# A change to a kernel

A Trainium2 kernel in Tile for eight cores. Each change is traced through the code before it is run; then its result is given, and at the end why.

## The inputs

From the reference program:

~~~python
kernel_name = 'mk_decoder_postln_d1_seqx_r4_80c8ec'
~~~

The reference program's inputs, by name, type and shape, before any split over the cores:

~~~text
x: bfloat16 [2, 512, 1024]
ctx_4096: bfloat16 [2, 1024, 1024]
L0_attn_Wq: bfloat16 [1024, 32, 32]
L0_attn_bq: bfloat16 [32, 32]
L0_attn_Wk: bfloat16 [1024, 32, 8]
L0_attn_bk: bfloat16 [32, 8]
L0_attn_Wv: bfloat16 [1024, 32, 8]
L0_attn_bv: bfloat16 [32, 8]
L0_xattn_x1_scale: bfloat16 [1]
L0_xattn_x1_zp: bfloat16 [1]
L0_xattn_x2_scale: bfloat16 [1]
L0_xattn_x2_zp: bfloat16 [1]
L0_ffn_gate_w: bfloat16 [1024, 8]
L0_ffn_up_w: bfloat16 [1024, 2048]
L0_ffn_down_w: bfloat16 [2048, 1024]
L0_ffn_fc1_w: bfloat16 [1024, 512]
L0_ffn_fc2_w: bfloat16 [512, 1024]
L0_ffn_expert_w: bfloat16 [512, 512]
L0_ffn_ln_gamma: bfloat16 [1024]
L0_ffn_ln_beta: bfloat16 [1024]
~~~

## The kernel

This version passes the check below.

~~~python
import concourse.bass as bass
import concourse.tile as tile
from concourse import mybir
from concourse.libnrt import PhysicalAddress, get_dma_mask_from_physical, logical_to_physical_core_id
from concourse.masks import make_identity
BF = mybir.dt.bfloat16
F32 = mybir.dt.float32
F16 = mybir.dt.float16
ACT = mybir.ActivationFunctionType
ALU = mybir.AluOpType
AX = mybir.AxisListType
EPS = 1e-5
QD = (64, 64, 128)
def input_shard_spec():
    return {
        "x": ("core_a", ("core_b", "hbm"), None),
        "ctx_4096": ("core_a", ("core_b", "hbm"), None),
        "L0_attn_Wq": (("core_b", "hbm"), None, None),
    }
def chip(arm):
    rank = arm.logical % 8
    phys = [logical_to_physical_core_id(arm.logical - rank + r, arm.node_id_4, trn_type="TRN2") for r in range(8)]
    return rank, arm.pa.phys, phys
def send(cc, arm, dst, src, sem, done):
    rank, me, phys = chip(arm)
    mask = get_dma_mask_from_physical(me, me)
    dsts = [bass.Dst(dst, write_sem=sem.sem)]
    for r in (rank ^ 2, rank ^ 3, rank ^ 1):
        pa = PhysicalAddress.from_phys(phys[r])
        assert get_dma_mask_from_physical(me, phys[r]) == mask
        dsts.append(bass.Dst(dst, rid=pa.rid, pnc=pa.pnc, write_sem=sem.sem))
    cc.remote_dma_fused([bass.RemoteDMATransfer(dma_engine_mask=mask, srcs=[src], dsts=dsts)], local_sem=done)
    return bin(mask).count("1")
def kernel(tc: tile.TileContext, ins: dict, outs: list) -> None:
    nc = tc.nc
    pid = nc.partition_id()
    with (
        nc.allow_low_precision("bf16 activations"),
        tc.sbuf_pool(name="w", bufs=1) as wp,
        tc.sbuf_pool(name="p", bufs=2) as pp,
        tc.psum_pool(name="ps", bufs=1) as ps,
    ):
        gath = wp.tile([128, 8, 2, 512], BF, name="gath")
        wqs = [wp.tile([128, 8, n], BF, name="wqs%d" % i) for i, n in enumerate(QD)]
        c16 = [wp.tile([128, 4, 1026], F16, name="c16_%d" % i) for i in range(2)]
        order = (1, 2, 3, 4, 5, 6, 7)
        halves = {1: (7, 8), 2: (0, 1), 3: (2, 3)}
        o_d = outs[0].rearrange("b s n -> (b s) n")
        with tc.collective(replica_groups=[list(range(8))], shared_outs=[gath[:]] + [t[:] for t in wqs + c16], sems=16) as cc:
            with tc.manual_schedule():
                fin = body(tc, nc, cc, ins, wp, pp, ps, wqs, c16)
            for arm in tc.SwitchCoreId([mybir.EngineType.Pool], n=256):
                rank, me, phys = chip(arm)
                cc.wait_inc(cc.sems[9], 16, block_collective=True)
                def put(to, slot, src, sem):
                    pa = PhysicalAddress.from_phys(phys[to])
                    mask = get_dma_mask_from_physical(me, phys[to])
                    cc.remote_dma(slot, src, remote_sem=cc.sems[sem], pid=pa.pnc, routing_id=pa.rid, dma_engine_mask=mask)
                def got(frm, slot, sem):
                    n = bin(get_dma_mask_from_physical(phys[frm], me)).count("1")
                    cc.wait_inc(cc.sems[sem], n, acquire=[slot])
                whole = {4: 4, 5: 5, 6: 15, 7: 6}
                if rank == 0:
                    for r in order:
                        if r in halves:
                            for h in (1, 0):
                                got(r, gath[:, r, h, :], halves[r][1 - h])
                        else:
                            got(5 if r == 7 else r, gath[:, r, :, :], whole[r])
                elif rank in halves:
                    for h in (1, 0):
                        put(0, gath[:, rank, h, :], fin[:, h], halves[rank][1 - h])
                elif rank == 7:
                    put(5, gath[:, 7, :, :], fin, 6)
                else:
                    put(0, gath[:, rank, :, :], fin, whole[rank])
                    if rank == 5:
                        got(7, gath[:, 7, :, :], 6)
                        put(0, gath[:, 7, :, :], gath[:, 7, :, :], 6)
        o_h = o_d.rearrange("t (h n) -> t h n", h=2)
        with tc.If(pid == 0):
            for r, n, h in ((0, 1, 1), (0, 1, 0), (1, 1, 1), (1, 1, 0), (2, 2, 1), (4, 1, None), (2, 1, 0), (5, 1, None), (3, 1, 0), (6, 1, None), (7, 1, None)):
                to = o_h[128 * r:128 * r + 128 * n].rearrange("(r p) h n -> p r h n", p=128)
                src = gath[:, r:r + n] if r else fin.rearrange("p (r h) n -> p r h n", r=1)
                if h is not None:
                    to, src = to[:, :, h, :], src[:, :, h, :]
                nc.sync.dma_start(out=to, in_=src)
def body(tc, nc, cc, ins, wp, pp, ps, wqs, c16):
    pe, dve, act, pool, sp = nc.tensor, nc.vector, nc.scalar, nc.gpsimd, nc.sync
    def W(shape, dt, name):
        return wp.tile(shape, dt, name=name)
    def small(n, name, dt=F32):
        return wp.tile([128, n], dt, name=name)
    def bank(tag, shape=(128, 512), dt=F32, name=None):
        return ps.tile(list(shape), dt, name=name or "ps_" + tag, tag=tag, bufs={"A": 2, "S": 2, "M": 2}.get(tag, 1))
    xs = W([128, 1024], BF, "xs")
    wq = W([128, 2, 1024], BF, "wq")
    wq_mine = [W([128, 2, n], BF, "wq_mine%d" % i) for i, n in enumerate(QD)]
    wk = W([128, 8, 256], BF, "wk")
    wv = W([128, 8, 256], BF, "wv")
    cx = W([128, 2, 1024], BF, "cx")
    cq = W([128, 2, 1026], F16, "cq")
    fc1 = W([128, 8, 512], BF, "fc1")
    gate = W([128, 8, 8], BF, "gate")
    up = W([128, 8, 2048], BF, "up")
    ew = W([128, 4, 512], BF, "ew")
    down = W([128, 16, 1024], BF, "down")
    fc2 = W([128, 4, 1024], BF, "fc2")
    rows = W([128, 1536], BF, "rows")
    sc = W([128, 4], BF, "sc")
    warm = W([128, 128], BF, "warm")
    ident = W([128, 128], BF, "ident")
    make_identity(nc, ident[:])
    dve.memset(warm[:], 0.0)
    row0 = W([128, 128], BF, "row0")
    dve.memset(row0[:], 0.0)
    dve.memset(row0[0:1, :], 1.0)
    dve.memset(rows[:, 0:1536], 0.0)
    ident16 = W([128, 128], F16, "ident16")
    ones = W([128, 128], BF, "ones")
    pool.memset(ones[:], 1.0)
    eps = W([128, 1], F32, "eps")
    dve.memset(eps[:], EPS)
    dve.tensor_copy(ident16[:], ident[:])
    act.preload_act_table_set("natural_log_exp_and_others")
    for i, n in enumerate(("L0_xattn_x1_scale", "L0_xattn_x1_zp", "L0_xattn_x2_scale", "L0_xattn_x2_zp")):
        (act if i < 2 else pool).dma_start(out=sc[:, i:i + 1], in_=ins[n][:].partition_broadcast(128))
    def row(name, at, n):
        src = ins[name]
        src = src.rearrange("(o d) h -> o (d h)", o=1) if len(src.shape) == 2 else src.rearrange("(o n) -> o n", o=1)
        sp.dma_start(out=rows[0:1, at:at + n], in_=src)
    kt = lambda w: w.rearrange("(k p) n -> p k n", p=128)
    kv = lambda w: w.rearrange("(k p) d g -> p k (d g)", p=128)
    for i in range(2):
        sp.dma_start(out=wq[:, i, :], in_=kv(ins["L0_attn_Wq"])[:, i, :])
    sp.dma_start(out=xs[:], in_=ins["x"][0])
    for i in range(2):
        sp.dma_start(out=wk[:, 4 * i:4 * i + 4, :], in_=kv(ins["L0_attn_Wk"])[:, 4 * i:4 * i + 4, :])
    row("L0_attn_bk", 1024, 256)
    row("L0_attn_bq", 0, 1024)
    junk = bank("A", name="junk")
    for _ in range(20):
        pe.matmul(junk[:, 0:128], lhsT=warm[:], rhs=warm[:], start=True, stop=True)
    wq4 = [wq[:, i, :].rearrange("p (c r) -> p c r", r=4) for i in range(2)]
    wsum = [bank("S", (128, 2, 64), name="wsum"), bank("S", (128, 192), name="wsum")]
    for i in range(2):
        for r in range(4):
            pe.matmul(wsum[0][:, i, :], lhsT=ident[:], rhs=wq4[i][:, 0:64, r], start=(r == 0), stop=(r == 3))
        if i == 0:
            for _ in range(5):
                pe.matmul(junk[:, 0:128], lhsT=warm[:], rhs=warm[:], start=True, stop=True)
    act.copy(wq_mine[0][:], wsum[0][:])
    for r in range(4):
        pe.matmul(wsum[1][:], lhsT=ident[:], rhs=wq4[1][:, 64:256, r], start=(r == 0), stop=(r == 3))
    for i, c in ((1, 0), (2, 64)):
        n = QD[i]
        act.copy(wq_mine[i][:, 1, :], wsum[1][:, c:c + n])
        dve.tensor_reduce(wq_mine[i][:, 0, :], wq4[0][:, 64 + c:64 + c + n, :], axis=AX.X, op=ALU.add)
    dve.tensor_copy(wv[0:1, 0, 0:1], wq_mine[1][0:1, 1, 0:1])
    for arm in tc.SwitchCoreId([mybir.EngineType.Pool], n=256):
        rank = arm.logical % 8
        for i in range(3):
            slot = wqs[i][:, 2 * (rank % 4):2 * (rank % 4) + 2, :]
            n = send(cc, arm, slot, wq_mine[i][:], cc.sems[12 + i], cc.sems[9])
            cc.wait_inc(cc.sems[9], n, acquire_for_writing=[wq_mine[i][:]])
    for i in range(3):
        cc.wait_inc(cc.sems[12 + i], 64, acquire=[wqs[i][:]])
    def filler(n, tile_):
        for _ in range(n):
            pe.matmul(tile_, lhsT=warm[:], rhs=warm[:], start=True, stop=True)
    def transposed(src, dt, idn, name, evac):
        t = W([128, 8, 128], dt, "t_" + name)
        for h in range(2):
            tp = bank("TV"[h], (128, 4, 128), dt, "tp_" + name)
            for k in range(4):
                pe.transpose(tp[:, k, :], src[:, 512 * h + 128 * k:512 * h + 128 * k + 128], idn[:])
            evac(h, t[:, 4 * h:4 * h + 4, :], tp[:])
        return t
    def copy2(h, o, i):
        if h == 0:
            dve.tensor_copy(o, i)
        else:
            act.copy(o, i)
    xT = transposed(xs, BF, ident, "x", copy2)
    xr = small(256, "xr")
    xs4 = xs[:].rearrange("p (c r) -> p c r", r=4)
    dve.tensor_reduce(xr[:, 0:128], xs4[:, 0:128, :], axis=AX.X, op=ALU.add)
    pool.tensor_tensor(out=xr[:, 128:256], in0=xs4[:, 128:256, 0], in1=xs4[:, 128:256, 1], op=ALU.add)
    for r in (2, 3):
        pool.tensor_tensor(out=xr[:, 128:256], in0=xr[:, 128:256], in1=xs4[:, 128:256, r], op=ALU.add)
    scf = small(4, "scf")
    dve.tensor_copy(scf[:], sc[:])
    rs = small(4, "rs")
    dve.reciprocal(rs[:], scf[:])
    offs = small(4, "offs")
    dve.tensor_scalar(out=offs[:], in0=scf[:], scalar1=1024.0, scalar2=None, op0=ALU.add)
    noff = small(1, "noff")
    act.activation(noff[:], offs[:, 1:2], ACT.Copy, scale=-1.0)
    noff2 = small(1, "noff2")
    act.activation(noff2[:], offs[:, 3:4], ACT.Copy, scale=-1.0)
    lnrs = small(1, "lnrs")
    act.activation(lnrs[:], rs[:, 0:1], ACT.Ln)
    sp.dma_start(out=wv[:], in_=kv(ins["L0_attn_Wv"]))
    row("L0_attn_bv", 1280, 256)
    sp.dma_start(out=cx[:], in_=kt(ins["ctx_4096"][0]))
    sp.dma_start(out=fc1[:], in_=kt(ins["L0_ffn_fc1_w"]))
    sp.dma_start(out=gate[:], in_=kt(ins["L0_ffn_gate_w"]))
    up_d = kt(ins["L0_ffn_up_w"])
    k_sb = W([128, 32, 8], BF, "k_sb")
    q_sb = W([128, 32, 8], BF, "q_sb")
    v_sb = W([128, 8, 32], BF, "v_sb")
    bq4 = rows[:, 0:1024].rearrange("p (c r) -> p r c", r=4)
    def kv_proj(w, b, tag):
        t = bank(tag, (128, 256), name="kv_ps")
        for k in range(8):
            pe.matmul(t[:], lhsT=xT[:, k, :], rhs=w[:, k, :], start=(k == 0), stop=False)
        pe.matmul(t[:], lhsT=row0[:], rhs=rows[:, b:b + 256], start=False, stop=True)
        return t
    filler(4, junk[:, 0:128])
    t = kv_proj(wk, 1024, "M")
    dve.tensor_copy(k_sb[:].rearrange("p e g -> p (e g)"), t[:])
    q_ps = [bank("A", (128, 64), name="q_ps"), bank("S", (128, 64), name="q_ps"), bank("S", (128, 128), name="q_ps")]
    parts = [slice(0, 64), slice(64, 128), slice(128, 256)]
    for i in range(3):
        for r in range(4):
            pe.matmul(q_ps[i][:], lhsT=row0[:], rhs=bq4[:, r, parts[i]], start=(r == 0), stop=False)
        for k in range(8):
            pe.matmul(q_ps[i][:], lhsT=xT[:, k, :], rhs=wqs[i][:, k, :], start=False, stop=(k == 7))
        act.copy(q_sb[:].rearrange("p d g -> p (d g)")[:, parts[i]], q_ps[i][:])
    s1 = small(5, "s1")
    s2 = small(5, "s2")
    sq = wk[:, 0:4, :].rearrange("p a b -> p (a b)")
    act.activation(sq, xs[:], ACT.Copy, scale=1 / 1024.0, accum_out=s1[:, 0:1])
    act.activation(sq, xs[:], ACT.Square, scale=1 / 32.0, accum_out=s2[:, 0:1])
    y1 = [bank("M", name="y1") for _ in range(2)]
    for h in range(2):
        pe.matmul(y1[h][:], lhsT=ident[:], rhs=xs[:, 512 * h:512 * h + 512], start=True, stop=True)
    DV = GV = 6
    p1s, ss, p2s, avs = {}, {}, {}, {}
    def P1(q, dv=DV):
        p1s[q] = p1 = pp.tile([128, 8, 32, 8], BF, name="p1", tag="p1", bufs=3)
        for eng, lo, hi in ((dve, 0, dv), (pool, dv, 8)):
            n = hi - lo
            eng.tensor_tensor(
                out=p1[:, lo:hi],
                in0=q_sb[:, 8 * q + lo:8 * q + hi, None, :].broadcast_to([128, n, 32, 8]),
                in1=k_sb[:, None, :, :].broadcast_to([128, n, 32, 8]),
                op=ALU.mult,
            )
    def S(q, mid=None):
        ss[q] = s = bank("S", (128, 8, 32), name="s")
        for g in range(8):
            if g == 4 and mid:
                mid()
            pe.matmul(s[:].rearrange("p d e -> p (d e)"), lhsT=ident[:], rhs=p1s[q][:, :, :, g].rearrange("p d e -> p (d e)"), start=(g == 0), stop=(g == 7))
    nms = {}
    def NM(q):
        nms[q] = nm = pp.tile([128, 8], BF, name="nm", tag="nm")
        dve.tensor_reduce(nm[:], ss[q][:], axis=AX.X, op=ALU.max, negate=True)
    def MX(q):
        s = ss[q]
        pe.matmul(s[:], lhsT=ident[:], rhs=nms[q][:, :, None].broadcast_to([128, 8, 32]), start=False, stop=True, skip_group_check=True)
    def EX(q):
        p2s[q] = p2 = pp.tile([128, 9, 8, 32], BF, name="p2", tag="p2", bufs=3)
        act.activation(p2[:, 8], ss[q][:], ACT.Exp, scale=float(1.0 / 32 ** 0.5))
    def P2(q, parts=1):
        p2 = p2s[q]
        w = 32 // parts
        for c in range(parts):
            es = slice(w * c, w * c + w)
            for eng, lo, hi in ((pool, GV, 8), (dve, 0, GV)):
                n = hi - lo
                eng.tensor_tensor(
                    out=p2[:, lo:hi, :, es],
                    in0=p2[:, 8:9, :, es].broadcast_to([128, n, 8, w]),
                    in1=v_sb[:, lo:hi, None, es].broadcast_to([128, n, 8, w]),
                    op=ALU.mult,
                )
    def AV(q, mid=None, at=12):
        avs[q] = av = bank("VT"[q % 2], (128, 8, 9), name="av")
        for e in range(32):
            if e == at and mid:
                mid()
            pe.matmul(av[:], lhsT=ident[:], rhs=p2s[q][:, :, :, e].rearrange("p g d -> p d g"), start=(e == 0), stop=(e == 31))
    ats = {}
    sa = small(4, "sa")
    def AT1(q):
        av = avs[q]
        rc = pp.tile([128, 8], F32, name="rc", tag="rc")
        dve.reciprocal(rc[:], av[:, :, 8])
        ats[q] = at = pp.tile([128, 8, 8], BF, name="at", tag="at")
        dve.scalar_tensor_tensor(
            out=at[:], in0=av[:, :, 0:8], scalar=1.0, in1=rc[:, :, None].broadcast_to([128, 8, 8]),
            op0=ALU.mult, op1=ALU.mult, accum_out=sa[:, q:q + 1],
        )
    def MO(q):
        at = ats[q]
        atf = at[:].rearrange("p d g -> p (d g)")
        wt = pp.tile([128, 64], F32, name="wt", tag="wt")
        dve.scalar_tensor_tensor(out=wt[:], in0=xr[:, 64 * q:64 * q + 64], scalar=0.5, in1=atf, op0=ALU.mult, op1=ALU.add)
        dve.scalar_tensor_tensor(out=s1[:, q + 1:q + 2], in0=sa[:, q:q + 1], scalar=4 / 1024.0, in1=s1[:, q:q + 1], op0=ALU.mult, op1=ALU.add)
        wj = pp.tile([128, 64], F32, name="wj", tag="wj")
        dve.tensor_tensor_reduce(
            out=wj[:], in0=atf, in1=wt[:], scale=4 / 1024.0, scalar=s2[:, q:q + 1],
            op0=ALU.mult, op1=ALU.add, accum_out=s2[:, q + 1:q + 2],
        )
    def AT2(q):
        at = ats[q]
        h, c = q // 2, 256 * (q % 2)
        pe.matmul(
            y1[h][:, c:c + 256], lhsT=ident[:],
            rhs=at[:].rearrange("p d g -> p (d g)")[:, :, None].broadcast_to([128, 64, 4]),
            start=False, stop=True, skip_group_check=True,
        )
    csum = small(2, "csum")
    def CC(k):
        dve.tensor_scalar(out=cx[:, k, :], in0=cx[:, k, :], scalar1=lo[:], scalar2=hi[:], op0=ALU.max, op1=ALU.min)
    def CA(k):
        act.activation(cq[:, k, 0:1024], cx[:, k, :], ACT.Identity, bias=offs[:, 3:4], scale=rs[:, 2:3], accum_out=csum[:, k:k + 1])
        act.activation(cq[:, k, 1024:1025], csum[:, k:k + 1], ACT.Identity, bias=noff2[:], scale=1.0 / 1024)
    def CS(k, then):
        for arm in tc.SwitchCoreId([mybir.EngineType.Pool], n=256):
            n = send(cc, arm, c16[k][:, arm.logical % 4, :], cq[:, k, :], cc.sems[10 + k], cc.sems[9])
            then()
            if k == 0:
                cc.wait_inc(cc.sems[9], n, acquire_for_writing=[cq[:, k, :]])
        cc.wait_inc(cc.sems[10 + k], 64, acquire=[c16[k][:]])
    def mx(q):
        if q not in nms:
            NM(q)
        MX(q)
        EX(q)
    P1(0, 7)
    lo = small(1, "lo")
    dve.scalar_tensor_tensor(out=lo[:], in0=scf[:, 3:4], scalar=-1.0, in1=scf[:, 2:3], op0=ALU.mult, op1=ALU.mult)
    hi = small(1, "hi")
    dve.scalar_tensor_tensor(out=hi[:], in0=scf[:, 2:3], scalar=255.0, in1=lo[:], op0=ALU.mult, op1=ALU.add)
    P1(1)
    S(0)
    P1(2)
    t = kv_proj(wv, 1280, "A")
    act.copy(v_sb[:], t[:].rearrange("p (e g) -> p g e", g=8))
    mx(0)
    CC(0)
    CC(1)
    dve.memset(cq[:, :, 1025:1026], 1.0)
    S(1)
    P2(0)
    CA(0)
    CS(0, lambda: pool.memset(up[0:1, 0, 0:1], 0.0))
    sp.dma_start(out=up[:, :, 0:512], in_=up_d[:, :, 0:512])
    S(2, mid=lambda: mx(1))
    P1(3)
    NM(2)
    AV(0)
    P2(1)
    CA(1)
    mx(2)
    AT1(0)
    S(3)
    CS(1, lambda: pool.memset(up[0:1, 0, 512:513], 0.0))
    for c in range(1, 4):
        sp.dma_start(out=up[:, :, 512 * c:512 * c + 512], in_=up_d[:, :, 512 * c:512 * c + 512])
    gam = W([128, 1024], BF, "gam")
    bet = W([128, 1024], BF, "bet")
    sp.dma_start(out=bet[:], in_=ins["L0_ffn_ln_beta"][:].partition_broadcast(128))
    sp.dma_start(out=gam[:], in_=ins["L0_ffn_ln_gamma"][:].partition_broadcast(128))
    sp.dma_start(out=ew[:], in_=kt(ins["L0_ffn_expert_w"]))
    sp.dma_start(out=fc2[:], in_=kt(ins["L0_ffn_fc2_w"]))
    dn_d = kt(ins["L0_ffn_down_w"])
    for h in range(2):
        for c in range(2):
            sp.dma_start(out=down[:, 8 * c:8 * c + 8, 512 * h:512 * h + 512], in_=dn_d[:, 8 * c:8 * c + 8, 512 * h:512 * h + 512])
    P2(2)
    AV(1, mid=lambda: mx(3), at=26)
    AT2(0)
    s12 = small(1, "s12")
    dve.tensor_tensor(out=s12[:], in0=scf[:, 0:1], in1=scf[:, 2:3], op=ALU.mult)
    ns12 = small(1, "ns12")
    dve.tensor_scalar(out=ns12[:], in0=s12[:], scalar1=-1.0, scalar2=None, op0=ALU.mult)
    MO(0)
    ns12z = small(1, "ns12z")
    dve.tensor_tensor(out=ns12z[:], in0=ns12[:], in1=offs[:, 3:4], op=ALU.mult)
    AT1(1)
    P2(3)
    AV(2, mid=lambda: AT2(1), at=20)
    y01 = W([128, 512], F32, "y01")
    act.copy(y01[:], y1[0][:])
    AT1(2)
    MO(1)
    MO(2)
    AV(3, mid=lambda: AT2(2), at=26)
    AT1(3)
    MO(3)
    AT2(3)
    junk = bank("A", name="junk2")
    filler(26, junk[:, 0:128])
    def ln_rstd(var, bias, name):
        l = small(1, name + "_l")
        act.activation(l[:], var, ACT.Ln, bias=bias)
        r = small(1, name + "_r")
        act.activation(r[:], l[:], ACT.Exp, scale=-0.5)
        return r
    mean1 = s1[:, 4:5]
    em = small(1, "em")
    dve.scalar_tensor_tensor(out=em[:], in0=mean1, scalar=mean1, in1=eps[:], op0=ALU.mult, op1=ALU.subtract, reverse1=True)
    l1 = small(1, "l1")
    act.activation(l1[:], s2[:, 4:5], ACT.Ln, bias=em[:])
    qa = small(1, "qa")
    act.activation(qa[:], l1[:], ACT.Exp, scale=-0.5, bias=lnrs[:])
    qb = small(1, "qb")
    dve.scalar_tensor_tensor(out=qb[:], in0=mean1, scalar=qa[:], in1=offs[:, 1:2], op0=ALU.mult, op1=ALU.subtract, reverse1=True)
    q1 = W([128, 1024], F16, "q1")
    def qclamp(cs):
        z = q1[:, cs]
        dve.tensor_scalar(out=z, in0=z, scalar1=1024.0, scalar2=1279.0, op0=ALU.max, op1=ALU.min)
    qt = [slice(256 * c, 256 * c + 256) for c in range(4)]
    q1T = W([128, 8, 128], F16, "q1T")
    qtp = [bank(t, (128, 2, 128), F16, "tp_q1") for t in "TVSA"]
    def qtr(c):
        for j in range(2):
            pe.transpose(qtp[c][:, j, :], q1[:, 256 * c + 128 * j:256 * c + 128 * j + 128], ident16[:])
    def qevac(c):
        to, frm = q1T[:, 2 * c:2 * c + 2, :], qtp[c][:]
        if c % 2:
            dve.tensor_scalar(out=to, in0=frm, scalar1=offs[:, 1:2], scalar2=None, op0=ALU.subtract)
        else:
            act.activation(to, frm, ACT.Identity, bias=noff[:])
    for c in (2, 3):
        act.activation(q1[:, qt[c]], y1[1][:, 256 * c - 512:256 * c - 256], ACT.Identity, bias=qb[:], scale=qa[:])
    for c, eng in ((0, dve), (1, pool)):
        eng.tensor_scalar(out=q1[:, qt[c]], in0=y01[:, qt[c]], scalar1=qa[:], scalar2=qb[:], op0=ALU.mult, op1=ALU.add)
    for c in range(4):
        qclamp(qt[c])
        qtr(c)
    for c in range(4):
        qevac(c)
    x1n = W([128, 1024], BF, "x1n")
    xa = small(1, "xa")
    dve.tensor_tensor(out=xa[:], in0=qa[:], in1=scf[:, 0:1], op=ALU.mult)
    xo = small(1, "xo")
    dve.tensor_scalar(out=xo[:], in0=mean1, scalar1=xa[:], scalar2=-1.0, op0=ALU.mult, op1=ALU.mult)
    o = [bank("S", name="o0"), bank("S", (128, 256), name="o1"), bank("A", (128, 256), name="o2")]
    ocols = [slice(0, 512), slice(512, 768), slice(768, 1024)]
    x2 = wk[:, 0:4, :].rearrange("p a b -> p (a b)")
    x2T = W([128, 8, 128], BF, "x2T")
    def xmm(i, ks):
        for k in ks:
            pe.matmul(o[i][:], lhsT=q1T[:, k, :], rhs=c16[k % 2][:, k // 2, ocols[i]], start=(k == 0), stop=(k == 7))
    def xout(i):
        dve.scalar_tensor_tensor(out=x2[:, ocols[i]], in0=o[i][:], scalar=s12[:], in1=x1n[:, ocols[i]], op0=ALU.mult, op1=ALU.add)
    om = bank("T", (128, 2), name="om")
    tps = [bank("V", (128, 4, 128), BF, "tp_x2"), bank("T", (128, 4, 128), BF, "tp_x2")]
    def tpx(ks):
        for k in ks:
            pe.transpose(tps[k // 4][:, k % 4, :], x2[:, 128 * k:128 * k + 128], ident[:])
    def tevac(eng, a, b):
        t = tps[a // 4][:, a % 4:a % 4 + b - a, :]
        (act.copy if eng is act else dve.tensor_copy)(x2T[:, a:b, :], t)
    xmm(0, range(2))
    for k in range(8):
        pe.matmul(om[:], lhsT=q1T[:, k, :], rhs=c16[k % 2][:, k // 2, 1024:1026], start=(k == 0), stop=(k == 7))
    xmm(0, range(2, 8))
    xmm(1, range(8))
    xp = small(1, "xp")
    dve.tensor_scalar(out=xp[:], in0=om[:, 0:1], scalar1=ns12[:], scalar2=xo[:], op0=ALU.mult, op1=ALU.add)
    xq = small(1, "xq")
    dve.scalar_tensor_tensor(out=xq[:], in0=om[:, 1:2], scalar=ns12z[:], in1=xp[:], op0=ALU.mult, op1=ALU.add)
    act.activation(x1n[:, 0:512], y1[0][:], ACT.Identity, bias=xq[:], scale=xa[:])
    dve.tensor_scalar(out=x1n[:, 512:1024], in0=y1[1][:], scalar1=xa[:], scalar2=xq[:], op0=ALU.mult, op1=ALU.add)
    st2 = W([128, 2, 6], F32, "st2")
    lat = bank("A", (128, 4, 128), name="lat")
    def fc1_mm(ks):
        for m in range(4):
            for k in ks:
                pe.matmul(
                    lat[:, m, :], lhsT=fc1[:, k, 128 * m:128 * m + 128], rhs=x2T[:, k, :],
                    start=(m == 0 and k == 0), stop=(k == 7), skip_group_check=True,
                )
    xout(0)
    tpx(range(4))
    tevac(act, 0, 4)
    xmm(2, range(8))
    xout(1)
    tpx((4, 5))
    tevac(act, 4, 6)
    fc1_mm(range(4))
    xout(2)
    tpx((6, 7))
    tevac(dve, 6, 8)
    fc1_mm((4, 5))
    fc1_mm((6, 7))
    for h in range(2):
        dve.bn_stats(st2[:, h, :], x2[:, 512 * h:512 * h + 512])
    mv2 = small(2, "mv2")
    dve.bn_aggr(mv2[:], st2[:].rearrange("p a b -> p (a b)"))
    ve2 = small(1, "ve2")
    dve.tensor_scalar(out=ve2[:], in0=mv2[:, 1:2], scalar1=EPS, scalar2=None, op0=ALU.add)
    eps3 = small(1, "eps3")
    dve.tensor_scalar(out=eps3[:], in0=ve2[:], scalar1=ve2[:], scalar2=EPS, op0=ALU.mult, op1=ALU.mult)
    lg = bank("T", (128, 8), name="lg")
    for k in range(8):
        pe.matmul(lg[:], lhsT=x2T[:, k, :], rhs=gate[:, k, :], start=(k == 0), stop=(k == 7))
    lat_sb = W([128, 4, 128], BF, "lat_sb")
    act.copy(lat_sb[:], lat[:])
    rstd2 = ln_rstd(ve2[:], 0.0, "ln2")
    top = small(8, "top")
    dve.max(top[:], lg[:])
    rw = small(1, "rw")
    dve.tensor_tensor(out=rw[:], in0=top[:, 0:1], in1=top[:, 1:2], op=ALU.add)
    drw = W([128, 128], BF, "drw")
    dve.tensor_scalar(out=drw[:], in0=ident[:], scalar1=rw[:], scalar2=None, op0=ALU.mult)
    hT = W([128, 16, 128], BF, "hT")
    def up_chunk(c):
        hp = bank("S", (128, 4, 128), name="hp")
        for j in range(4):
            m = 4 * c + j
            for k in range(8):
                pe.matmul(hp[:, j, :], lhsT=up[:, k, 128 * m:128 * m + 128], rhs=x2T[:, k, :], start=(k == 0), stop=(k == 7))
        rT = pp.tile([128, 4, 128], BF, name="rT", tag="rT")
        act.activation(rT[:], hp[:], ACT.Relu)
        dve.tensor_tensor(out=hT[:, 4 * c:4 * c + 4, :], in0=rT[:], in1=rT[:], op=ALU.mult)
    up_chunk(0)
    rwb = bank("A", (128, 128), name="rwb")
    pe.matmul(rwb[:], lhsT=ones[:], rhs=drw[:], start=True, stop=True)
    rwb_sb = W([128, 128], F32, "rwb_sb")
    act.copy(rwb_sb[:], rwb[:])
    xb = wk[:, 4:8, :].rearrange("p a b -> p (a b)")
    act.activation(xb, x2, ACT.Copy, scale=rstd2[:])
    up_chunk(1)
    pool.tensor_tensor(out=xb, in0=xb, in1=bet[:], op=ALU.add)
    up_chunk(2)
    eo = bank("V", (128, 4, 128), name="eo")
    for m in range(4):
        for k in range(4):
            pe.matmul(eo[:, m, :], lhsT=ew[:, k, 128 * m:128 * m + 128], rhs=lat_sb[:, k, :], start=(k == 0), stop=(k == 3))
    eT = W([128, 4, 128], BF, "eT")
    dve.tensor_tensor(out=eT[:], in0=eo[:], in1=rwb_sb[:, None, :].broadcast_to([128, 4, 128]), op=ALU.mult)
    up_chunk(3)
    nident = W([128, 128], BF, "nident")
    dve.tensor_scalar(out=nident[:], in0=ident[:], scalar1=-1.0, scalar2=None, op0=ALU.mult)
    fg = wv[:, 0:4, :].rearrange("p a b -> p (a b)")
    djunk = xT[:].rearrange("p a b -> p (a b)")
    ajunk = xs
    cols = [slice(0, 512), slice(512, 768), slice(768, 896), slice(896, 1024)]
    last, head = cols[3], slice(0, 896)
    N = 1024.0
    def dots(out, a, b, scale, init=0.0, junk=None):
        dve.tensor_tensor_reduce(out=junk, in0=a, in1=b, scale=scale, scalar=init, op0=ALU.mult, op1=ALU.add, accum_out=out)
    stx = W([128, 2, 6], F32, "stx")
    for h in range(2):
        dve.bn_stats(stx[:, h, :], xb[:, 512 * h:512 * h + 512])
    mvx = small(2, "mvx")
    dve.bn_aggr(mvx[:], stx[:].rearrange("p a b -> p (a b)"))
    vxe = small(1, "vxe")
    dve.tensor_scalar(out=vxe[:], in0=mvx[:, 1:2], scalar1=EPS, scalar2=None, op0=ALU.add)
    xc = x2
    dve.tensor_scalar(out=xc, in0=xb, scalar1=mvx[:, 0:1], scalar2=None, op0=ALU.subtract)
    su = W([128, 3, 3], F32, "su")
    uu = small(3, "uu")
    sg = small(2, "sg")
    gg = small(1, "gg")
    act.activation(ajunk[:, head], gam[:, head], ACT.Copy, scale=-1.0, accum_out=sg[:, 0:1])
    act.activation(ajunk[:, head], gam[:, head], ACT.Square, scale=1 / 32.0, accum_out=gg[:])
    dots(sg[:, 1:2], xc[:, head], gam[:, head], -2 / N, junk=djunk[:, head])
    f = [bank("M", name="f0"), bank("M", (128, 256), name="f1"), bank("A", (128, 128), name="f2"), bank("T", (128, 128), name="f3")]
    st3 = W([128, 4, 6], F32, "st3")
    for i in range(4):
        c = cols[i]
        for m in range(16):
            pe.matmul(f[i][:], lhsT=hT[:, m, :], rhs=down[:, m, c], start=(m == 0), stop=False)
        for k in range(4):
            pe.matmul(f[i][:], lhsT=eT[:, k, :], rhs=fc2[:, k, c], start=False, stop=(k == 3))
        if i < 3:
            before = lambda j: su[:, i - 1, j:j + 1] if i else 0.0
            dots(su[:, i, 0:1], f[i][:], gam[:, c], 1.0, before(0), fg[:, c])
            dve.bn_stats(st3[:, i, :], f[i][:])
            act.activation(ajunk[:, c], fg[:, c], ACT.Square, scale=1 / 32.0, accum_out=uu[:, i:i + 1])
            dots(su[:, i, 1:2], fg[:, c], xc[:, c], 2 / N, before(1), djunk[:, c])
            n = c.stop - c.start
            at = (c.start + 512) % 1024
            dots(su[:, i, 2:3], fg[:, c], gam[:, c], -2 / N, before(2), djunk[:, at:at + n])
    uu3 = small(1, "uu3")
    dve.tensor_reduce(uu3[:], uu[:], axis=AX.X, op=ALU.add)
    dve.bn_stats(st3[:, 3, :], f[3][:])
    mv3 = small(2, "mv3")
    dve.bn_aggr(mv3[:], st3[:].rearrange("p a b -> p (a b)"))
    m3 = mv3[:, 0:1]
    ycols = [slice(512, 896), last, slice(0, 384), slice(384, 512)]
    y3 = [bank(b, (128, c.stop - c.start), name="y3") for b, c in zip("SVSM", ycols)]
    for i in (0, 2, 3):
        pe.matmul(y3[i][:], lhsT=ident[:], rhs=fg[:, ycols[i]], start=True, stop=False)
    l3 = small(1, "l3")
    act.activation(l3[:], mv3[:, 1:2], ACT.Ln, bias=eps3[:])
    dm = W([128, 128], BF, "dm")
    pool.tensor_scalar(out=dm[:], in0=ident[:], scalar1=m3, scalar2=-1.0, op0=ALU.mult, op1=ALU.mult)
    for i in (0, 2, 3):
        pe.matmul(y3[i][:], lhsT=dm[:], rhs=gam[:, ycols[i]], start=False, stop=False)
    se = small(1, "se")
    dve.scalar_tensor_tensor(out=fg[:, last], in0=f[3][:], scalar=m3, in1=gam[:, last], op0=ALU.subtract, op1=ALU.mult, accum_out=se[:])
    s3 = W([128, 1], BF, "s3")
    act.activation(s3[:], l3[:], ACT.Exp, scale=0.5)
    ee1 = small(1, "ee1")
    act.activation(ajunk[:, last], fg[:, last], ACT.Square, scale=1 / 32.0, accum_out=ee1[:])
    n = small(2, "n")
    dve.scalar_tensor_tensor(out=n[:], in0=sg[:], scalar=m3, in1=su[:, 2, 0:2], op0=ALU.mult, op1=ALU.add)
    t = small(1, "t")
    pool.tensor_scalar(out=t[:], in0=gg[:], scalar1=m3, scalar2=su[:, 2, 2:3], op0=ALU.mult, op1=ALU.add)
    ee0 = small(1, "ee0")
    pool.tensor_scalar(out=ee0[:], in0=t[:], scalar1=m3, scalar2=uu3[:], op0=ALU.mult, op1=ALU.add)
    pe.matmul(y3[1][:], lhsT=ident[:], rhs=fg[:, last], start=True, stop=False)
    m4 = small(1, "m4")
    dve.tensor_scalar(out=m4[:], in0=n[:, 0:1], scalar1=se[:], scalar2=1 / N, op0=ALU.add, op1=ALU.mult)
    xi = small(1, "xi")
    dve.scalar_tensor_tensor(out=xi[:], in0=s3[:], scalar=vxe[:], in1=n[:, 1:2], op0=ALU.mult, op1=ALU.add)
    dr = W([128, 128], BF, "dr")
    dve.tensor_scalar(out=dr[:], in0=ident[:], scalar1=s3[:], scalar2=None, op0=ALU.mult)
    xe = small(1, "xe")
    dots(xe[:], fg[:, last], xc[:, last], 2 / N, xi[:], djunk[:, 0:128])
    for i in range(4):
        pe.matmul(y3[i][:], lhsT=dr[:], rhs=xc[:, ycols[i]], start=False, stop=True)
    ve = small(1, "ve")
    dve.scalar_tensor_tensor(out=ve[:], in0=m4[:], scalar=m4[:], in1=ee0[:], op0=ALU.mult, op1=ALU.subtract, reverse1=True)
    v4 = small(1, "v4")
    dve.scalar_tensor_tensor(out=v4[:], in0=s3[:], scalar=xe[:], in1=ve[:], op0=ALU.mult, op1=ALU.add)
    rstd4 = ln_rstd(v4[:], ee1[:], "ln4")
    nmr4 = small(1, "nmr4")
    dve.tensor_scalar(out=nmr4[:], in0=m4[:], scalar1=rstd4[:], scalar2=-1.0, op0=ALU.mult, op1=ALU.mult)
    fin = W([128, 1024], BF, "fin")
    for i in range(4):
        c = ycols[i]
        if i in (0, 3):
            dve.tensor_scalar(out=fin[:, c], in0=y3[i][:], scalar1=m4[:], scalar2=rstd4[:], op0=ALU.subtract, op1=ALU.mult)
        else:
            act.activation(fin[:, c], y3[i][:], ACT.Identity, bias=nmr4[:], scale=rstd4[:])
    return fin[:].rearrange("p (h n) -> p h n", h=2)
~~~

## The check

Each version is built for the chip and then run in the instruction-level simulator with its race detector on. The run must end, and the outputs must be finite and agree with the reference within bounds. A version can fail by a data race, a semaphore race, a deadlock, NaN or inf, wrong values, a read of memory that it has not written, or a refusal by the build. The simulator fills memory that was never written with NaN and refuses most reads of bytes that still belong to an earlier tile. Tile gives a tile its slot at its first write; tiles of one tag take their slots in the order in which the code first writes them, while other ready work may be reordered; a deadlock over slots is found when the kernel is built.

## Change 1, to the kernel above

~~~diff
--- before.py
+++ after.py
@@ -16,6 +16,7 @@
         "x": ("core_a", ("core_b", "hbm"), None),
         "ctx_4096": ("core_a", ("core_b", "hbm"), None),
         "L0_attn_Wq": (("core_b", "hbm"), None, None),
+        "L0_ffn_expert_w": (("core_b", "hbm"), None),
     }
 def chip(arm):
     rank = arm.logical % 8
@@ -43,12 +44,13 @@
         gath = wp.tile([128, 8, 2, 512], BF, name="gath")
         wqs = [wp.tile([128, 8, n], BF, name="wqs%d" % i) for i, n in enumerate(QD)]
         c16 = [wp.tile([128, 4, 1026], F16, name="c16_%d" % i) for i in range(2)]
+        em = wp.tile([128, 4, 1024], BF, name="emall")
         order = (1, 2, 3, 4, 5, 6, 7)
         halves = {1: (7, 8), 2: (0, 1), 3: (2, 3)}
         o_d = outs[0].rearrange("b s n -> (b s) n")
-        with tc.collective(replica_groups=[list(range(8))], shared_outs=[gath[:]] + [t[:] for t in wqs + c16], sems=16) as cc:
+        with tc.collective(replica_groups=[list(range(8))], shared_outs=[gath[:]] + [t[:] for t in wqs + c16 + [em]], sems=17) as cc:
             with tc.manual_schedule():
-                fin = body(tc, nc, cc, ins, wp, pp, ps, wqs, c16)
+                fin = body(tc, nc, cc, ins, wp, pp, ps, wqs, c16, em)
             for arm in tc.SwitchCoreId([mybir.EngineType.Pool], n=256):
                 rank, me, phys = chip(arm)
                 cc.wait_inc(cc.sems[9], 16, block_collective=True)
@@ -85,7 +87,7 @@
                 if h is not None:
                     to, src = to[:, :, h, :], src[:, :, h, :]
                 nc.sync.dma_start(out=to, in_=src)
-def body(tc, nc, cc, ins, wp, pp, ps, wqs, c16):
+def body(tc, nc, cc, ins, wp, pp, ps, wqs, c16, em_all):
     pe, dve, act, pool, sp = nc.tensor, nc.vector, nc.scalar, nc.gpsimd, nc.sync
     def W(shape, dt, name):
         return wp.tile(shape, dt, name=name)
@@ -103,7 +105,7 @@
     fc1 = W([128, 8, 512], BF, "fc1")
     gate = W([128, 8, 8], BF, "gate")
     up = W([128, 8, 2048], BF, "up")
-    ew = W([128, 4, 512], BF, "ew")
+    ew = W([128, 512], BF, "ew")
     down = W([128, 16, 1024], BF, "down")
     fc2 = W([128, 4, 1024], BF, "fc2")
     rows = W([128, 1536], BF, "rows")
@@ -203,8 +205,10 @@
     sp.dma_start(out=wv[:], in_=kv(ins["L0_attn_Wv"]))
     row("L0_attn_bv", 1280, 256)
     sp.dma_start(out=cx[:], in_=kt(ins["ctx_4096"][0]))
-    sp.dma_start(out=fc1[:], in_=kt(ins["L0_ffn_fc1_w"]))
-    sp.dma_start(out=gate[:], in_=kt(ins["L0_ffn_gate_w"]))
+    sp.dma_start(out=ew[:], in_=ins["L0_ffn_expert_w"][:, :])
+    sp.dma_start(out=fc2[:], in_=kt(ins["L0_ffn_fc2_w"]))
+    bet = W([128, 1024], BF, "bet")
+    sp.dma_start(out=bet[:], in_=ins["L0_ffn_ln_beta"][:].partition_broadcast(128))
     up_d = kt(ins["L0_ffn_up_w"])
     k_sb = W([128, 32, 8], BF, "k_sb")
     q_sb = W([128, 32, 8], BF, "q_sb")
@@ -322,8 +326,7 @@
         for arm in tc.SwitchCoreId([mybir.EngineType.Pool], n=256):
             n = send(cc, arm, c16[k][:, arm.logical % 4, :], cq[:, k, :], cc.sems[10 + k], cc.sems[9])
             then()
-            if k == 0:
-                cc.wait_inc(cc.sems[9], n, acquire_for_writing=[cq[:, k, :]])
+            cc.wait_inc(cc.sems[9], n, acquire_for_writing=[cq[:, k, :]])
         cc.wait_inc(cc.sems[10 + k], 64, acquire=[c16[k][:]])
     def mx(q):
         if q not in nms:
@@ -347,9 +350,17 @@
     S(1)
     P2(0)
     CA(0)
-    CS(0, lambda: pool.memset(up[0:1, 0, 0:1], 0.0))
-    sp.dma_start(out=up[:, :, 0:512], in_=up_d[:, :, 0:512])
-    S(2, mid=lambda: mx(1))
+    CS(0, lambda: pool.memset(fc1[0:1, 0, 0:1], 0.0))
+    sp.dma_start(out=fc1[:], in_=kt(ins["L0_ffn_fc1_w"]))
+    sp.dma_start(out=gate[:], in_=kt(ins["L0_ffn_gate_w"]))
+    ewp = bank("A", (128, 4, 128), BF, name="ewp")
+    def ew_transposed():
+        for m in range(4):
+            pe.transpose(ewp[:, m, :], ew[:, 128 * m:128 * m + 128], ident[:])
+    def mid():
+        ew_transposed()
+        mx(1)
+    S(2, mid=mid)
     P1(3)
     NM(2)
     AV(0)
@@ -358,19 +369,13 @@
     mx(2)
     AT1(0)
     S(3)
-    CS(1, lambda: pool.memset(up[0:1, 0, 512:513], 0.0))
-    for c in range(1, 4):
+    CS(1, lambda: pool.memset(up[0:1, 0, 0:1], 0.0))
+    for c in range(4):
         sp.dma_start(out=up[:, :, 512 * c:512 * c + 512], in_=up_d[:, :, 512 * c:512 * c + 512])
     gam = W([128, 1024], BF, "gam")
-    bet = W([128, 1024], BF, "bet")
-    sp.dma_start(out=bet[:], in_=ins["L0_ffn_ln_beta"][:].partition_broadcast(128))
     sp.dma_start(out=gam[:], in_=ins["L0_ffn_ln_gamma"][:].partition_broadcast(128))
-    sp.dma_start(out=ew[:], in_=kt(ins["L0_ffn_expert_w"]))
-    sp.dma_start(out=fc2[:], in_=kt(ins["L0_ffn_fc2_w"]))
-    dn_d = kt(ins["L0_ffn_down_w"])
-    for h in range(2):
-        for c in range(2):
-            sp.dma_start(out=down[:, 8 * c:8 * c + 8, 512 * h:512 * h + 512], in_=dn_d[:, 8 * c:8 * c + 8, 512 * h:512 * h + 512])
+    ewT = wq[:, 1, 0:512].rearrange("p (m k) -> p m k", m=4)
+    act.copy(ewT, ewp[:])
     P2(2)
     AV(1, mid=lambda: mx(3), at=26)
     AT2(0)
@@ -392,9 +397,16 @@
     AV(3, mid=lambda: AT2(2), at=26)
     AT1(3)
     MO(3)
+    emp = [bank("A", name="emp") for _ in range(2)]
+    def em_mm(h, ms):
+        for m in ms:
+            pe.matmul(emp[h][:], lhsT=ewT[:, m, :], rhs=fc2[:, m, 512 * h:512 * h + 512], start=(m == 0), stop=(m == 3))
+    em_mm(0, range(3))
     AT2(3)
-    junk = bank("A", name="junk2")
-    filler(26, junk[:, 0:128])
+    em_mm(0, (3,))
+    em_mm(1, range(4))
+    junk = bank("V", name="junk2")
+    filler(6, junk[:, 0:128])
     def ln_rstd(var, bias, name):
         l = small(1, name + "_l")
         act.activation(l[:], var, ACT.Ln, bias=bias)
@@ -416,7 +428,9 @@
         dve.tensor_scalar(out=z, in0=z, scalar1=1024.0, scalar2=1279.0, op0=ALU.max, op1=ALU.min)
     qt = [slice(256 * c, 256 * c + 256) for c in range(4)]
     q1T = W([128, 8, 128], F16, "q1T")
-    qtp = [bank(t, (128, 2, 128), F16, "tp_q1") for t in "TVSA"]
+    qtp = [bank(t, (128, 2, 128), F16, "tp_q1") for t in "TV"]
+    qs = bank("S", (128, 4, 128), F16, "tp_q1")
+    qtp += [qs[:, 0:2, :], qs[:, 2:4, :]]
     def qtr(c):
         for j in range(2):
             pe.transpose(qtp[c][:, j, :], q1[:, 256 * c + 128 * j:256 * c + 128 * j + 128], ident16[:])
@@ -435,7 +449,20 @@
         qtr(c)
     for c in range(4):
         qevac(c)
-    x1n = W([128, 1024], BF, "x1n")
+    em_mine = wq[:, 0, :]
+    for h in range(2):
+        act.copy(em_mine[:, 512 * h:512 * h + 512], emp[h][:])
+    for arm in tc.SwitchCoreId([mybir.EngineType.Pool], n=256):
+        send(cc, arm, em_all[:, arm.logical % 4, :], em_mine, cc.sems[16], cc.sems[9])
+        pool.memset(down[0:1, 0, 0:1], 0.0)
+        pool.memset(down[0:1, 0, 512:513], 0.0)
+    cc.wait_inc(cc.sems[16], 64, acquire=[em_all[:]])
+    dn_d = kt(ins["L0_ffn_down_w"])
+    for c in range(2):
+        sp.dma_start(out=down[:, 8 * c:8 * c + 8, 0:512], in_=dn_d[:, 8 * c:8 * c + 8, 0:512])
+    for n in (512, 768):
+        sp.dma_start(out=down[:, :, n:n + 256], in_=dn_d[:, :, n:n + 256])
+    x1n = fc2[:, 2, :]
     xa = small(1, "xa")
     dve.tensor_tensor(out=xa[:], in0=qa[:], in1=scf[:, 0:1], op=ALU.mult)
     xo = small(1, "xo")
@@ -501,8 +528,6 @@
     lg = bank("T", (128, 8), name="lg")
     for k in range(8):
         pe.matmul(lg[:], lhsT=x2T[:, k, :], rhs=gate[:, k, :], start=(k == 0), stop=(k == 7))
-    lat_sb = W([128, 4, 128], BF, "lat_sb")
-    act.copy(lat_sb[:], lat[:])
     rstd2 = ln_rstd(ve2[:], 0.0, "ln2")
     top = small(8, "top")
     dve.max(top[:], lg[:])
@@ -510,7 +535,7 @@
     dve.tensor_tensor(out=rw[:], in0=top[:, 0:1], in1=top[:, 1:2], op=ALU.add)
     drw = W([128, 128], BF, "drw")
     dve.tensor_scalar(out=drw[:], in0=ident[:], scalar1=rw[:], scalar2=None, op0=ALU.mult)
-    hT = W([128, 16, 128], BF, "hT")
+    hT = fc2[:, 0:2, :].rearrange("p a (b n) -> p (a b) n", n=128)
     def up_chunk(c):
         hp = bank("S", (128, 4, 128), name="hp")
         for j in range(4):
@@ -525,17 +550,13 @@
     pe.matmul(rwb[:], lhsT=ones[:], rhs=drw[:], start=True, stop=True)
     rwb_sb = W([128, 128], F32, "rwb_sb")
     act.copy(rwb_sb[:], rwb[:])
+    eT = W([128, 4, 128], BF, "eT")
+    dve.tensor_tensor(out=eT[:], in0=lat[:], in1=rwb_sb[:, None, :].broadcast_to([128, 4, 128]), op=ALU.mult)
     xb = wk[:, 4:8, :].rearrange("p a b -> p (a b)")
     act.activation(xb, x2, ACT.Copy, scale=rstd2[:])
     up_chunk(1)
     pool.tensor_tensor(out=xb, in0=xb, in1=bet[:], op=ALU.add)
     up_chunk(2)
-    eo = bank("V", (128, 4, 128), name="eo")
-    for m in range(4):
-        for k in range(4):
-            pe.matmul(eo[:, m, :], lhsT=ew[:, k, 128 * m:128 * m + 128], rhs=lat_sb[:, k, :], start=(k == 0), stop=(k == 3))
-    eT = W([128, 4, 128], BF, "eT")
-    dve.tensor_tensor(out=eT[:], in0=eo[:], in1=rwb_sb[:, None, :].broadcast_to([128, 4, 128]), op=ALU.mult)
     up_chunk(3)
     nident = W([128, 128], BF, "nident")
     dve.tensor_scalar(out=nident[:], in0=ident[:], scalar1=-1.0, scalar2=None, op0=ALU.mult)
@@ -570,7 +591,7 @@
         for m in range(16):
             pe.matmul(f[i][:], lhsT=hT[:, m, :], rhs=down[:, m, c], start=(m == 0), stop=False)
         for k in range(4):
-            pe.matmul(f[i][:], lhsT=eT[:, k, :], rhs=fc2[:, k, c], start=False, stop=(k == 3))
+            pe.matmul(f[i][:], lhsT=eT[:, k, :], rhs=em_all[:, k, c], start=False, stop=(k == 3))
         if i < 3:
             before = lambda j: su[:, i - 1, j:j + 1] if i else 0.0
             dots(su[:, i, 0:1], f[i][:], gam[:, c], 1.0, before(0), fg[:, c])
~~~

### Trace

1. The hunks, in the diff's order.
 - Shard spec: `L0_ffn_expert_w` is split on rows over ("core_b","hbm").
 - `kernel`: tile `emall` [128,4,1024] BF joins `shared_outs`; `sems=17`; `body` gets `em_all`.
 - `ew` shrinks to [128,512]. Early SP loads become `ew`, `fc2`, `bet`; `fc1` and `gate` move behind `CS(0)`, all of `up` behind `CS(1)`, `down` behind a new send.
 - `CS`: the wait on `sems[9]` now runs for both k.
 - `ewp` (tag A) gets transposes inside `S(2)`; `ewT` lies in `wq[:, 1, 0:512]`.
 - `emp` (tag A, two tiles) gets `em_mm`; `junk2` moves to tag V with 6 fillers.
 - `qtp`: T, V and two halves of one S tile `qs`.
 - `em_mine` lies in `wq[:, 0, :]` and is sent under `sems[16]`; `x1n` and `hT` lie in `fc2`; `lat_sb` and `eo` go; `eT` reads `lat`; the last products read `em_all`.

2. Algebra. Formerly f gained (rw · lat·ew)·fc2, with only copies between. Now eT = lat · rw, and em = ew·fc2 is formed once. The scaling by rw is per token and `rwb_sb[:, None, :]` broadcasts over the latent chunks, so it commutes with both products. The bf16 roundings of lat_sb and of eo scaled are replaced by those of lat scaled and of em, which are of similar size. Nothing nonlinear stood between, so the values stay close.

3. Which rows does each core hold? `Wq` has the same split, and its pieces are put at `2*(rank % 4)` in 128-row units; thus rank%4 is the row-shard index. For the expert weight, 512/4 = 128 rows, and `ins[...][:, :]` is [128,512], matching `ew`. `ewp[:, m, :]` is column block m transposed: partitions are the middle index, the free axis is the core's rows. `em_mm` uses `lhsT=ewT[:, m, :]`, `rhs=fc2[:, m, ...]`, m = 0..3, giving [own rows, 512] per half. Slot `em_all[:, rank % 4, :]` therefore holds rows 128k onward, which is what `eT[:, k, :]` contracts with. The peers rank^1, ^2, ^3 remain in the same group of four. Indexing agrees.

4. Semaphores. Can `sems[9]` mix increments of two sends? Each q-weight send is followed by a wait of n; `CS(0)` by n; `CS(1)` now by n as well. The em send is unwaited, so only its 16 is outstanding at `cc.wait_inc(cc.sems[9], 16, block_collective=True)`. Before, `CS(1)` was the unwaited one; the role has moved to the em send. `sems[16]` is a fresh index (0..16 exist with 17) and gets 16 from each of four senders, so 64 matches the wait. All 16 per sender are needed, as the Trainium skill says of DMA completion: only the full count shows that data has landed. No two sends are in flight on `sems[9]` together.

5. Is there a cap on the collective's semaphore count? The printed lines do not show one; the chip has 256 per core. Nothing here decides against 17.

6. Tag A, two slots, in first-write order: junk, q_ps, kv_ps, ewp, emp0, emp1, o2, lat, rwb, f2. kv_ps takes junk's slot after `filler(4, ...)`. ewp takes q_ps's after `act.copy(q_sb...)`. emp0 takes kv_ps's after the v_sb copy. emp1 takes ewp's after `act.copy(ewT, ewp[:])`, issued well before `em_mm`. o2 follows the em_mine copy of half 0, lat that of half 1. The suspicious case is rwb: `lat` is now held until `eT`, and `eT` needs rwb. rwb takes o2's slot, free after `xout(2)`, which is earlier than the rwb matmul. f2 follows later. No cycle.

7. Tag S: two wsum, two q_ps, ss0..ss3, qs, o0, o1, hp, two y3. One allocation replaces one, and o1 needs qs or an older tile freed by the evacuations, which precede `xmm(1)`. Tag V: tp_x, av0, av2, junk2, tp_q1, tps[0], y3; junk2 needs `AT1(2)`, already issued. Tag T is unchanged in order: tp_x, av1, av3, tp_q1, om, tps[1], lg, f3. The allocations close.

8. `qs` is 4·128·2 = 1024 bytes, one bank. `qevac(2)` on ACT and `qevac(3)` on DVE read that same bank. The Trainium skill counts reads by two engines on one bank and quadrant as a collision unless ordered. Both halves belong to one tile, and Tile serialises same-bank accesses by two engines within a tensor. These 2-byte transposes overwrite and never accumulate, so a later one clearing the bits harms nothing; all four `qtr` calls precede the evacuations anyway.

9. `ew_transposed()` runs at g == 4 in the middle of the ss2 group, and `AT2(3)` between m = 2 and m = 3 of emp0. Do the bit clears reach the open groups? The zero region is one bank, and ewp, ss2, emp0 and y1 are distinct live tiles in distinct banks. Partial sums survive.

10. Reused bytes. `wq` is read by the wsum matmuls and by the DVE reduction of `wq4[0]`, all long before ewT or em_mine is written; the sends read `wq_mine`, not `wq`. em_mine is never rewritten, so its unwaited send is safe. `fc2` is last read by `em_mm`; x1n (row 2) and hT (rows 0 and 1: 2·8 = 16 blocks of 128) are written afterwards, as views of that same tile, so the dependency is seen. Rows do not overlap, and eT's products no longer read fc2.

11. Loads. `fc1` and `down` are gated by Pool memsets that the DMA overwrites: down is covered by [0:512] in two halves, then 512..767 and 768..1023. `up` gets four chunks after its memset. `gate`, `bet`, `gam` and `fc1` are read only later, through their own tiles. `dn_d` is defined before its new use, and `bet` is defined once.

12. Could Pool hang? The em send waits for ACT copies, which follow `qevac(0)`, `qevac(2)` and emp; those need Pool's own q1 piece (c = 1), issued earlier on Pool. The arrival wait depends on peers' sends, none of which waits on this arrival. SP stalls behind the memset until the em send, holding only `down` at that point.

13. Operands: the `ew` transposes are BF in and out; `eT` has one PSUM input and one SBUF input on DVE; Pool touches SBUF only. Space per partition: +8192 for emall, −3072 ew, −2048 x1n, −1024 lat_sb, −4096 hT, a net fall of 2048 bytes. The local name `em` in `body` is a separate tile named "em", while the new one is "emall".

14. Forecast: no fault was found. The riskiest new access is the last products' read of `em_all`, written by four cores; `cc.wait_inc(cc.sems[16], 64, acquire=[em_all[:]])` closes it. What remains is the unseen limit on semaphores and the small change in rounding. The version should pass.

Verdict before the run: it passes the check (chance of passing: 83 in 100).

### Result

The version passed the check.

## Why change 1 passed

A near version deadlocked:

~~~text
concourse.bass_interp.DeadlockException: Deadlock detected!
Tile em_3710 (needed by I-3711, InstTensorScalarPtr from kernel.py::418) is waiting for a slot of tag 'em' (without tag= or offset=, a tile's tag is its name) of pool 'w' (bufs=1); all of that tag's slots are held by em_116.
If the tiles on a line above must be live at the same time, raise bufs= for their tag or give some of them another tag.
Core 0, ins I-3713, InstActivation from kernel.py::420 deadlocked waiting for instruction I-3711, InstTensorScalarPtr from kernel.py::418 to complete in instruction I-3713
[cut]
~~~

From that version to this one:

~~~diff
--- before.py
+++ after.py
@@ -45,5 +45,5 @@
         wqs = [wp.tile([128, 8, n], BF, name="wqs%d" % i) for i, n in enumerate(QD)]
         c16 = [wp.tile([128, 4, 1026], F16, name="c16_%d" % i) for i in range(2)]
-        em = wp.tile([128, 4, 1024], BF, name="em")
+        em = wp.tile([128, 4, 1024], BF, name="emall")
         order = (1, 2, 3, 4, 5, 6, 7)
         halves = {1: (7, 8), 2: (0, 1), 3: (2, 3)}
~~~

The riskiest spot is a tile name. In `body`, `em = small(1, "em")` takes a tile from pool `w`, which has `bufs=1`. The message states the rule: without `tag=` or `offset=`, a tile's tag is its name. The new gather tile comes from the same pool, and `em = wp.tile([128, 4, 1024], BF, name="emall")` gives it a tag of its own.

The near version differs only in `name="em"`. There, em_116 held the tag's single slot when em_3710, needed by I-3711, asked for it. I-3713, an activation, waited on I-3711; it is likely `act.activation(l1[:], ...)`, which takes `bias=em[:]`.

The code shows why no release could come. The gather tile is last read by the matmuls with `rhs=em_all[:, k, c]`. Those use `eT`, computed through `lat` from `x2`, from `q1`, from `qa`, from `l1`, and so from the small `em`. Each tile therefore waited on the other.

The local variable `em` in `kernel` is harmless; only the tile name counts.

The arrival of data is covered separately: `cc.wait_inc(cc.sems[16], 64, acquire=[em_all[:]])` makes later reads of the gathered tile wait for the count.

On a chip. No chip run of this version is shown, and a pass in the simulator leaves that open.

The trace in hindsight. Step 13 touched the deciding line by noting that the tiles are named "em" and "emall", but did not say that a shared name would share one slot; step 14 named the `em_all` read as the riskiest place instead.

Step 4 is false in "No two sends are in flight on `sems[9]` together". A `cc.wait_inc` on one of `cc.sems` without `block_collective` itself holds no engine; with `acquire_for_writing`, of the later accesses to those buffers only the writes wait. The three `wqs` sends follow one another on `sems[9]` with no printed line holding the next.

Step 5's doubt, whether 17 semaphores are allowed, rested on an unprinted limit; the pass settles it for this check. The pass also settles the rounding doubt within the check's bounds.

To carry over. When a change adds a tile to a pool with `bufs=1`, compare its `name=` with every other untagged tile name of that pool, helper functions included. A repeated name shares one slot, and it deadlocks if the earlier tile's last read depends on the later tile.
